# A change to a kernel

A Trainium2 kernel in Tile. Each change is traced through the code before it is run; then its result is given, and at the end why.

## The inputs

From the reference program:

~~~python
kernel_name = 'mk_adj_resnorm_d4_adj_512_239d31'
~~~

The reference program's inputs, by name, type and shape:

~~~text
x: float32 [3327, 512]
adj: int32 [3327, 3327]
L0_gnn_W: float32 [8, 512, 64]
L0_gnn_a1: float32 [8, 64]
L0_gnn_a2: float32 [8, 64]
L1_gnn_W_self: float32 [512, 512]
L1_gnn_b_self: float32 [512]
L1_gnn_W_nb: float32 [512, 512]
L1_gnn_b_nb: float32 [512]
L1_gnn_W_comb: float32 [1024, 512]
L1_gnn_b_comb: float32 [512]
L2_gnn_W_nb: float32 [512, 512]
L2_gnn_b_nb: float32 [512]
L2_gnn_W_line: float32 [512, 512]
L2_gnn_b_line: float32 [512]
L3_gnn_W: float32 [4, 128, 128]
L3_gnn_a: float32 [4, 256]
~~~

## The kernel

This version passes the check below. Parts that the changes do not touch are left out, as marked.

~~~python
from contextlib import ExitStack
import concourse.bass as bass
import concourse.tile as tile
from concourse import mybir
from concourse.masks import make_identity
from concourse._compat import with_exitstack
# ... lines 7 to 12 stand in the diff
U32 = mybir.dt.uint32
I16 = mybir.dt.int16
AF = mybir.ActivationFunctionType
ALU = mybir.AluOpType
AX = mybir.AxisListType
PSUM = bass.MemoryType.PSUM
DRAM = bass.MemoryType.DRAM
P = 128
# ... lines 21 to 26 left out
def general_path(
    ctx: ExitStack,
# ... lines 29 to 40 left out
    l2_w_nb: bass.AP,
    l2_b_nb: bass.AP,
    l2_w_line: bass.AP,
# ... lines 44 to 47 left out
):
    nc = tc.nc
    N, D = x.shape
    NB = (N + P - 1) // P
    NP = NB * P
    LAST = N - (NB - 1) * P
    DC = D // P
    def row(src, n, rows=P):
        return bass.AP(tensor=src.tensor, offset=src.offset, ap=[[0, rows], [1, n]])
    const = ctx.enter_context(tc.tile_pool(name="const", bufs=1))
    dram = ctx.enter_context(tc.tile_pool(name="dram", bufs=1, space=DRAM))
    ident = const.tile([P, P], F32, name="ident")
    make_identity(nc, ident)
    ident_b = const.tile([P, P], BF16, name="ident_b")
    nc.vector.tensor_copy(ident_b, ident)
# ... lines 63 to 72 left out
    if LAST < P:
# ... lines 74 to 103 left out
    def layernorm_store(fin, y, b, dst):
        st = fin.tile([P, 6], F32, name="st")
        nc.vector.bn_stats(st, y)
        mv = fin.tile([P, 2], F32, name="mv")
        nc.vector.bn_aggr(mv, st)
        rs = fin.tile([P, 1], F32, name="rs")
# ... lines 110 to 118 left out
    def columns_to_rows(ps, pool, dst, cols, n):
        for c0 in range(0, n, P):
            k = min(P, n - c0)
            pt = ps.tile([P, P], F32, name="pt_rows", tag="tr")
# ... lines 123 to 126 left out
    def gat(lname, src, dst, H, OUT, load_weights, first):
        FUSED = OUT < P
        M = OUT + 1 if FUSED else OUT
        HM = H * M
        with ExitStack() as lay:
            keep = lay.enter_context(tc.tile_pool(name=lname + "keep", bufs=1))
# ... lines 133 to 143 left out
            with tc.tile_pool(name=lname + "pw", bufs=1) as wp, \
                    tc.tile_pool(name=lname + "px", bufs=3) as xp, \
                    tc.tile_pool(name=lname + "pp", bufs=2, space=PSUM) as ps:
# ... lines 147 to 153 left out
                for b in range(NB):
                    xb = xp.tile([P, D], F32, name="xb")
                    load_block(xb, src, b)
                    pt = ps.tile([P, DC, P], F32, name="pt")
                    for c in range(DC):
                        nc.tensor.transpose(pt[:, c, :], xb[:, c * P:(c + 1) * P], ident)
                    xt = xp.tile([P, DC, P], F32, name="xt")
# ... lines 161 to 178 left out
            with ExitStack() as pa:
                one = pa.enter_context(tc.tile_pool(name=lname + "a1", bufs=1))
                two = pa.enter_context(tc.tile_pool(name=lname + "a2", bufs=2))
# ... lines 182 to 216 left out
            with tc.tile_pool(name=lname + "s", bufs=2) as sp, \
                    tc.tile_pool(name=lname + "sp", bufs=2, space=PSUM) as ps:
# ... lines 219 to 232 left out
            with ExitStack() as pm:
                one = pm.enter_context(tc.tile_pool(name=lname + "m1", bufs=1))
                two = pm.enter_context(tc.tile_pool(name=lname + "m2", bufs=2))
# ... lines 236 to 243 left out
                with tc.tile_pool(name=lname + "cp", bufs=1, space=PSUM) as ps:
# ... lines 245 to 252 left out
                G = 512 // M
                for b0, nb in chunks(7):
                    W = nb * P
# ... lines 256 to 261 left out
                    for h in range(H):
                        ur = two.tile([P, 2, 7 * P], F32, name="ur")
                        for s in range(2):
                            r0 = (h * 2 + s) * NB + b0
                            nc.sync.dma_start(ur[:, s, :W], row(uv_d[r0:r0 + nb, :], W))
                        acc = ps.tile([P, 2, 512], F32, name="acc")
# ... lines 268 to 301 left out
                        for q0 in range(0, nb, G):
                            n = min(G, nb - q0)
                            pt = ps.tile([P, G, M], F32, name="pt", tag="tr")
# ... lines 305 to 322 left out
    def aggregate(lname, src, dst, edge, rrow, load_weights, dense):
        with ExitStack() as lay:
            one = lay.enter_context(tc.tile_pool(name=lname + "1", bufs=1))
            two = lay.enter_context(tc.tile_pool(name=lname + "2", bufs=2))
            three = lay.enter_context(tc.tile_pool(name=lname + "3", bufs=3))
            fin = lay.enter_context(tc.tile_pool(name=lname + "f", bufs=2))
            pa = lay.enter_context(tc.tile_pool(name=lname + "pa", bufs=1, space=PSUM))
            ps = lay.enter_context(tc.tile_pool(name=lname + "ps", bufs=2, space=PSUM))
            weights = load_weights(one, two, ps)
# ... lines 332 to 334 left out
            for b0, nb in chunks(4):
                W = nb * P
# ... lines 337 to 340 left out
                acc = pa.tile([P, DC, 512], F32, name="acc")
# ... lines 342 to 348 left out
                at = two.tile([P, DC, 4 * P], F32, name="at")
                for c in range(DC):
                    nc.vector.tensor_mul(at[:, c, :W], acc[:, c, :W], rr[:, :W])
                xt = two.tile([P, DC, 4 * P], F32, name="xt")
                for c in range(DC):
                    pt = ps.tile([P, 512], F32, name="pt")
# ... lines 355 to 358 left out
    def transposed_weight(one, two, ps, src, name):
        wt = one.tile([P, DC, D], F32, name=name)
        raw = two.tile([P, DC, D], F32, name="raw", bufs=1)
        nc.sync.dma_start(raw, src.rearrange("(c p) d -> p c d", p=P))
        for c in range(DC):
            pt = ps.tile([P, 512], F32, name="pt")
# ... lines 365 to 368 left out
    def l0_weights(wp, xp):
        H, _, OUT = l0_w.shape
# ... lines 371 to 374 left out
        for s, src in enumerate((l0_a1, l0_a2)):
# ... lines 376 to 380 left out
    def l1_weights(one, two, ps):
        ws = one.tile([P, DC, D], F32, name="ws")
        nc.sync.dma_start(ws, l1_w_self.rearrange("(c p) o -> p c o", p=P))
        wn = one.tile([P, DC, D], F32, name="wn")
        nc.sync.dma_start(wn, l1_w_nb.rearrange("(c p) o -> p c o", p=P))
        wc = one.tile([P, 2 * DC, D], F32, name="wc")
# ... lines 387 to 394 left out
    def l1_dense(one, fin, ps, weights, b0, nb, at, xt, xr, dst):
        ws, wn, wc, bc, bs = weights
        W = nb * P
        comb = one.tile([P, 2 * DC, 4 * P], F32, name="comb")
        for s, (w, v) in enumerate(((ws, xt), (wn, at))):
            for o in range(DC):
                pt = ps.tile([P, 512], F32, name="pt")
# ... lines 402 to 405 left out
        for q in range(nb):
            po = ps.tile([P, D], F32, name="po")
            for c in range(2 * DC):
                nc.tensor.matmul(po, comb[:, c, q * P:(q + 1) * P], wc[:, c, :],
# ... lines 410 to 417 left out
    def l2_weights(one, two, ps):
        wn = transposed_weight(one, two, ps, l2_w_nb, "wn")
        wl = transposed_weight(one, two, ps, l2_w_line, "wl")
# ... lines 421 to 424 left out
        return wn, wl, bn, bl
    def l2_dense(one, fin, ps, weights, b0, nb, at, xt, xr, dst):
        wn, wl, bn, bl = weights
        for q in range(nb):
            z = []
            for name, w, bias, v in (("xj", wn, bn, at), ("xi", wl, bl, xt)):
# ... lines 431 to 435 left out
                nc.vector.tensor_add(zz, po, bias)
                nc.vector.scalar_tensor_tensor(zz, zz, SAGE_ALPHA, zz, ALU.mult, ALU.max)
                z.append(zz)
            y = fin.tile([P, D], F32, name="e")
            nc.vector.scalar_tensor_tensor(y, z[0], nonempty[:, b0 + q:b0 + q + 1], z[1], ALU.mult, ALU.add)
# ... lines 441 to 443 left out
    def l3_weights(wp, xp):
        H, K, OUT = l3_w.shape
        Q = OUT // 4
        raw = wp.tile([P, H, 4, Q], F32, name="raw")
        nc.sync.dma_start(raw.rearrange("p h s q -> p h (s q)"), l3_w.rearrange("h p o -> p h o"))
        neg = wp.tile([P, H, 4, Q], F32, name="neg")
        nc.vector.tensor_scalar(neg, raw, -1.0, None, ALU.mult)
        w = wp.tile([P, DC, H, OUT], F32, name="w")
        r, i, j, k = range(4)
        table = (((raw, r), (raw, i), (raw, j), (raw, k)),
                 ((neg, i), (raw, r), (raw, k), (neg, j)),
                 ((neg, j), (neg, k), (raw, r), (raw, i)),
                 ((neg, k), (raw, j), (neg, i), (raw, r)))
        for c in range(4):
            for s in range(4):
                part, at = table[c][s]
                nc.vector.tensor_copy(w[:, c, :, s * Q:(s + 1) * Q], part[:, :, at, :])
        a = wp.tile([P, 2, H, OUT], F32, name="a")
# ... lines 462 to 465 left out
    gat("l3", xs_d[2], out, l3_w.shape[0], l3_w.shape[2], l3_weights, False)
HEAVY = ((0, 9, 14, 120, 9, 3), (9, 18, 14, 120, 9, 3), (18, 27, 14, 120, 9, 3))
CAPS = (0, 19, 15, 13, 11, 10, 10, 9, 9, 8, 8, 7, 7, 7, 7, 7, 6, 6, 6, 6, 6, 6, 6, 6, 5, 5)
SLOTS = (0, 48, 40, 40, 32, 32, 32, 32, 32) + (24,) * 17
# ... lines 470 to 479 stand in the diff
        self.cuts, self.L, self.K, self.rounds, self.at = cuts, L, K, rounds, at
        self.idx = pool.tile([P, L], U32, name=f"idx{name}")
        self.dst = pool.tile([P, L], BF16, name=f"dst{name}")
        self.nmid = pool.tile([P, 1], F32, name=f"nmid{name}")
class Banks:
    def __init__(self, rest, **pools):
        self.rest, self.pools, self.shared = rest, pools, {}
    def tile(self, *args, **kw):
        tag = kw.pop("tag", kw["name"])
# ... lines 489 to 503 stand in the diff
    def __init__(self):
        self.live = []
    def add(self, stages):
        self.live.append(stages)
    def step(self):
        for stages in list(self.live):
            if next(stages, self) is self:
                self.live.remove(stages)
    def drain(self, between=lambda: None):
        while self.live:
            self.step()
            between()
@with_exitstack
def sparse_path(ctx, tc, flag_i, x, adj, l0_w, l0_a1, l0_a2, l1_w_self, l1_b_self, l1_w_nb, l1_b_nb,
                l1_w_comb, l1_b_comb, l2_w_nb, l2_b_nb, l2_w_line, l2_b_line, l3_w, l3_a, out):
    nc = tc.nc
    N, D = x.shape
    NB = (N + P - 1) // P
    NP = NB * P
    LAST = N - (NB - 1) * P
    DC = D // P
    HW = NP // 2
    assert LAST == P - 1 and NB % 2 == 0
    def row(src, n, rows=P):
        return bass.AP(tensor=src.tensor, offset=src.offset, ap=[[0, rows], [1, n]])
    def pool_in(lay, name, bufs=1, **kw):
        return lay.enter_context(tc.tile_pool(name=name, bufs=bufs, reuse_waits="tile", **kw))
    const = pool_in(ctx, "s_const")
    dram = ctx.enter_context(tc.tile_pool(name="s_dram", bufs=1, space=DRAM))
    keep = pool_in(ctx, "s_keep")
    lists = []
    for b in range(NB):
        parts = HEAVY if b == 0 else ((0, SEGMENTS[b], CAPS[b], SLOTS[b], SEGMENTS[b], 1),)
        total = parts[-1][1]
        lists.append([])
        for q, (s0, s1, L, K, n, rounds) in enumerate(parts):
            cuts = [int(NP * ((s0 + (s1 - s0) * s / n) / total) ** 2) // 2 * 2 for s in range(n + 1)]
            cuts = [c for i, c in enumerate(cuts) if i in (0, n) or c >= 8 * rounds]
            lists[b].append(EdgeList(keep, f"{b}_{q}", cuts, L, K, rounds, sum(map(len, lists)) - 0))
# ... lines 543 to 555 left out
    def iota(name, n, dtype, step, base, mult, pool=const):
        t = pool.tile([P, n], dtype, name=name)
        nc.gpsimd.iota(t, pattern=[[step, n]], base=base, channel_multiplier=mult,
                       allow_small_or_imprecise_dtypes=True)
        return t
    ident = const.tile([P, P], F32, name="s_ident")
    make_identity(nc, ident)
    ones = const.tile([P, P], F32, name="s_ones")
    nc.gpsimd.memset(ones, 1.0)
    place = iota("place", LMAX * P, I16, 1, 0, 0)
# ... lines 566 to 572 left out
    before = const.tile([P, P], F32, name="before")
# ... lines 574 to 577 left out
    step = const.tile([P, P], F32, name="step")
# ... lines 579 to 584 left out
    H0, _, OUT0 = l0_w.shape
    H3, _, OUT3 = l3_w.shape
    ROWS = N + 2
    t0_d = dram.tile([ROWS, H0 * (OUT0 + 2)], F32, name="t0_d")
    t1_d = dram.tile([ROWS, 3 * D], BF16, name="t1_d")
    z1_d = dram.tile([NP, D], F32, name="z1_d")
    t2_d = dram.tile([ROWS, 3 * D], BF16, name="t2_d")
    t3_d = dram.tile([ROWS, H3 * (OUT3 + 2)], F32, name="t3_d")
    def rows_of(b):
        return [(0, P)] if b < NB - 1 else [(0, 112), (112, LAST)]
    def store(dst_d, b, t, shift=0):
        for p0, p1 in rows_of(b):
            nc.sync.dma_start(dst_d[shift + b * P + p0:shift + b * P + p1, :], t[p0:p1])
    def load(t, src_d, b):
        if b == NB - 1:
            nc.gpsimd.memset(t[96:P, :], 0.0)
        for p0, p1 in rows_of(b):
            nc.sync.dma_start(t[p0:p1], src_d[b * P + p0:b * P + p1, :])
    def transposed(pool, ps, src, xsum=None, b=0):
        pt = ps.tile([P, DC, P], F32, name="pt", tag="tr")
        for c in range(DC):
            nc.tensor.transpose(pt[:, c, :], src[:, c * P:(c + 1) * P], ident)
        xt = pool.tile([P, DC, P], F32, name="xt")
        if xsum is None:
            nc.scalar.copy(xt, pt)
            return xt
        n = LAST if b == NB - 1 else P
        for c in range(DC):
            nc.scalar.activation(xt[:, c, :n], pt[:, c, :n], AF.Identity, accum_out=xsum[:, c, b:b + 1])
        if n < P:
            nc.scalar.copy(xt[:, :, n:], pt[:, :, n:])
        return xt
    def times(ps, xt, w):
        po = ps.tile([P, D], F32, name="po")
        for c in range(DC):
            nc.tensor.matmul(po, xt[:, c, :], w[:, c], start=c == 0, stop=c == DC - 1)
        return po
    def moments(fin, y):
        st = fin.tile([P, 6], F32, name="st")
        nc.vector.bn_stats(st, y)
        mv = fin.tile([P, 2], F32, name="mv")
        nc.vector.bn_aggr(mv, st)
        return mv
    def rstd(fin, mv):
        for _ in range(AHEAD):
            yield
        rs = fin.tile([P, 1], F32, name="rs")
        nc.gpsimd.tensor_scalar(rs, mv[:, 1:2], EPS, 1.0, ALU.add, ALU.mult)
        nc.gpsimd.tensor_tensor(rs, rs, mhalf, ALU.pow)
        yield
        return rs
    def root(fin, mv):
        r0 = fin.tile([P, 1], F32, name="r0")
        nc.scalar.activation(r0, mv[:, 1:2], AF.Sqrt, bias=eps)
        yield
        nc.vector.reciprocal(r0, r0)
        rs = fin.tile([P, 1], F32, name="rs")
        nc.vector.scalar_tensor_tensor(rs, mv[:, 1:2], EPS, r0, ALU.add, ALU.mult)
        nc.vector.scalar_tensor_tensor(rs, rs, -0.5, r0, ALU.mult, ALU.mult)
        nc.vector.scalar_tensor_tensor(rs, rs, 1.5, r0, ALU.add, ALU.mult)
        return rs
    def pieces(t3, t, src=None):
        src = t if src is None else src
        nc.scalar.copy(t3[:, 0], src)
        yield
        nc.vector.tensor_sub(t, src, t3[:, 0])
        yield
        nc.scalar.copy(t3[:, 1], t)
        yield
# ... lines 654 to 659 stand in the diff
            nc.gpsimd.memset(ab[1][:, HW - 1:], 0)
        def fetch(b):
            ab = abs_[b % len(abs_)]
            for s in range(2):
# ... lines 664 to 669 left out
        def masks(b, ab):
            ms = []
            for s in range(2):
                m = m0[:, s * HW:(s + 1) * HW] if b == 0 else big.tile([P, HW], BF16, name="m", bufs=2)
                nc.scalar.activation(m, ab[s], AF.Sign, accum_out=half[:, s, b:b + 1])
                ms.append(m)
# ... lines 676 to 678 left out
        for b in range(NB):
            ab = fetch(b + 1) if b + 1 < NB else None
            val = big.tile([P, NP], U16, name="val")
# ... lines 682 to 684 left out
            if many:
                nc.vector.tensor_add(deg[:, b:b + 1], half[:, 0, b:b + 1], half[:, 1, b:b + 1])
                lone = mid.tile([P, 1], F32, name="lone")
                nc.vector.tensor_scalar(lone, deg[:, b:b + 1], 0.0, None, ALU.is_equal)
            for q, l in enumerate(lists[b]):
                L, K, cuts, rounds, a = l.L, l.K, l.cuts, l.rounds, l.at
# ... lines 691 to 695 left out
                cand = mid.tile([P, n, 8], F32, name="cand")
                for s in range(len(cuts) - 1):
# ... lines 698 to 703 left out
                    if s == (len(cuts) - 1) // 2:
                        if q == 0 and ab is not None:
# ... lines 706 to 708 left out
                sl = mid.tile([P, K + 1], F32, name="sl")
# ... lines 710 to 715 left out
                some = mid.tile([P, K], F32, name="some")
# ... lines 717 to 736 left out
                W = K + 2
                G = min(SPAN, 512 // W)
# ... lines 739 to 763 left out
    def groups():
        for b in range(NB):
            at = 0
            for l in lists[b]:
                n = -(-l.L // GROUP)
                c0 = 0
# ... lines 770 to 783 left out
    def select(pool, which, c0, g, dtype=F32, s=None):
# ... lines 785 to 789 left out
    class Gat:
        def __init__(self, name, table, H, OUT, w, wa, k):
            self.table, self.H, self.OUT, self.w, self.wa, self.k = table, H, OUT, w, wa, k
            self.M = OUT + 2
            self.fall = keep.tile([P, 3 * H, NB], F32, name=name + "fall")
            self.own = keep.tile([P, 3, 2 * H, NB], BF16, name=name + "own")
            self.xsum = keep.tile([P, DC, NB], F32, name=name + "xsum")
# ... lines 797 to 802 left out
        def write(self, b, pool, pw, pf):
            H, OUT = self.H, self.OUT
            tb = pool.tile([P, H, self.M], F32, name="tg")
# ... lines 806 to 811 left out
        def finish(self, pool, ps):
            H, OUT = self.H, self.OUT
# ... lines 814 to 822 left out
            pt = ps.tile([P, DC, P], F32, name="ptm", tag="tr")
            nc.tensor.transpose(pt[:2 * H, 0, :], mx, ident)
            mc = pool.tile([2 * H, 1], F32, name="mc")
            nc.vector.tensor_reduce(mc, pt[:2 * H, 0, :], AX.X, ALU.max)
            dg = pool.tile([2 * H, 2 * H], F32, name="dgm")
            nc.vector.tensor_scalar(dg, ident[:2 * H, :2 * H], mc, None, ALU.mult)
            pb = ps.tile([P, 512], F32, name="pb", tag="tr")
# ... lines 830 to 833 left out
            nc.vector.tensor_scalar(mean[:, :, OUT + 1], bc[0:1, :H], GAT_ALPHA, None, ALU.mult)
            for r in range(2):
                nc.sync.dma_start(self.table[r:r + 1, :], mean.rearrange("p h m -> p (h m)"))
# ... lines 837 to 839 left out
            nc.vector.scalar_tensor_tensor(sh, sh, GAT_ALPHA, sh, ALU.mult, ALU.max)
# ... lines 841 to 843 left out
            nc.vector.scalar_tensor_tensor(v, f1, GAT_ALPHA, sh, ALU.mult, ALU.subtract)
            for _ in pieces(self.own, self.fall[:, H:, :]):
                pass
            sp = pool.tile([P, H], F32, name="sp")
            nc.vector.tensor_add(sp, bc[:, :H], bc[:, H:])
            mxs = pool.tile([P, 1], F32, name="mxs")
            nc.vector.tensor_reduce(mxs, sp, AX.X, ALU.max)
            nc.vector.tensor_scalar(spread[:, self.k:self.k + 1], mxs, RANGE, None, ALU.is_gt)
        def group(self, item, pools, accs, done, sall=None):
            b, l, c0, g, at = item
            ring, sp, pacc, pone = pools
            H, OUT, M = self.H, self.OUT, self.M
            hh = H // 2
            G = gather(ring, self.table, l, c0, g)
            far = sp.tile([P, GROUP * P], I16, name="far")
            nc.scalar.activation(far[:, :g * P], place[:, c0 * P:(c0 + g) * P], AF.Abs, bias=l.nmid, scale=2.0)
            yield
            have = kept(sall, b, at, g)
            ds = sp.tile([P, GROUP * P], BF16, name="ds")
            nc.vector.tensor_scalar(ds[:, :g * P], far[:, :g * P], dgs[:, l.at:l.at + 1], None, ALU.is_lt)
            yield
            pe = pone.tile([P, GROUP, 2, H], F32, name="pe")
            for c in range(g):
                for k in range(3):
                    nc.tensor.matmul(pe[:, c], ds[:, c * P:(c + 1) * P], self.own[:, k, :, b],
                                     start=k == 0, stop=k == 2)
            yield
            sc = sp.tile([P, GROUP, 2, H], F32, name="sc")
            Gh = G.rearrange("p c (h m) -> p c h m", m=M)
            nc.vector.tensor_tensor(sc[:, :g], pe[:, :g], Gh[:, :, :, OUT:].rearrange("p c h s -> p c s h"), ALU.add)
            nc.vector.tensor_tensor(sc[:, :g, 0], sc[:, :g, 0], sc[:, :g, 1], ALU.max)
            w = pone.tile([P, GROUP, H], F32, name="w")
            nc.scalar.activation(w[:, :g], sc[:, :g, 0], AF.Exp)
            nc.scalar.activation(Gh[:, :, :, OUT], sc[:, :g, 0], AF.Exp)
            if have is None:
# ... lines 879 to 885 stand in the diff
                                 w[:, :g].rearrange("p c (h o) -> p (c h) o", o=1).to_broadcast([P, g * H, OUT]))
            yield
            if at == 0:
                accs[b] = [pacc.tile([P, hh, M], F32, name="acc") for s in range(2)]
            for c in range(g):
                for s in range(2):
                    nc.tensor.matmul(accs[b][s], S[:, c, :], G[:, c, s * hh * M:(s + 1) * hh * M],
                                     start=at + c == 0, stop=at + c == chunks_of[b] - 1)
            ring.done()
            if at + g == chunks_of[b]:
                done(b, accs.pop(b))
        def summed(self, fin, acc, xb):
            H, OUT = self.H, self.OUT
# ... lines 899 to 901 left out
            for s in range(2):
                nc.vector.tensor_scalar(rden[:, s], acc[s][:, :, OUT:OUT + 1], 1e-30, None, ALU.max)
            nc.vector.reciprocal(rden, rden)
            for s in range(2):
                nc.vector.tensor_mul(h[:, s], acc[s][:, :, :OUT], rden[:, s].to_broadcast([P, hh, OUT]))
# ... lines 907 to 912 left out
            mv = moments(fin, e)
            rs = yield from rstd(fin, mv)
            return e, mv, rs
# ... lines 916 to 919 left out
                nc.vector.tensor_mul(pr, w[:, c], a[:, s])
                nc.vector.tensor_reduce(wa[:, c, s * H:(s + 1) * H], pr, AX.X, ALU.add)
    wpool = pool_in(ctx, "s_w")
    bias1 = wpool.tile([P, D], F32, name="bias1")
# ... lines 924 to 950 stand in the diff
        g0 = Gat("g0", t0_d, H0, OUT0, w0, wa0, 0)
        next(made)
        score_weights(wa0, xp, w0, a0, H0, OUT0)
        def projection(b):
            load(xres[b], x, b)
            yield
            xt = transposed(xp, ps, xres[b], g0.xsum, b)
            yield
            pw, pf = g0.products(ps, xt)
# ... lines 960 to 966 stand in the diff
            bs = wp.tile([P, 2 * DC, 1], F32, name="bs")
            with nc.allow_non_contiguous_dma(reason="two small biases"):
                nc.sync.dma_start(bs[:, :DC, 0], l1_b_self.rearrange("(c p) -> p c", p=P))
                nc.sync.dma_start(bs[:, DC:, 0], l1_b_nb.rearrange("(c p) -> p c", p=P))
            for s, (src, o) in enumerate(((l1_w_self, wx), (l1_w_nb, wn))):
                for i in range(DC):
                    raw = xp.tile([P, D], F32, name="raw")
                    nc.sync.dma_start(raw, src[i * P:(i + 1) * P, :])
                    yield
                    rt = transposed(xp, ps, raw)
                    yield
                    po = times(ps, rt, wc[:, s * DC:(s + 1) * DC, :])
                    nc.scalar.copy(o[:, i, :], po)
            pb = ps.tile([P, D], F32, name="po")
            for k in range(2 * DC):
                bb = wp.tile([P, P], F32, name="bb", bufs=2)
                nc.vector.tensor_copy(bb, bs[:, k].to_broadcast([P, P]))
# ... lines 984 to 997 stand in the diff
                    nc.vector.scalar_tensor_tensor(m0, so_far, KEEP, m0, ALU.is_le, ALU.mult)
                for c0 in range(0, NB, 8):
                    g = min(8, NB - c0)
                    yield
                    pt = banks.tile([P, 8, P], BF16, name="lp")
                    for c in range(g):
                        nc.tensor.transpose(pt[:, c, :], m0[:, (c0 + c) * P:(c0 + c + 1) * P], ident16)
                    nc.scalar.activation(o[:, c0:c0 + g, :], pt[:, :g, :], AF.Identity, saturate=False)
        ready, whole = -1, True
        def more(n=1):
            nonlocal ready, whole
            for k in range(n):
                b = next(made, None)
                whole = b is not None or ready == NB - 1
                ready = ready if b is None else b
        fused = Stages()
        for t in range(NB):
            work.add(projection(t))
            work.step()
# ... lines 1017 to 1020 left out
                fused.add(first_rows())
            fused.step()
        work.drain(more)
        fused.drain(more)
# ... lines 1025 to 1033 stand in the diff
    def layer0(b, acc):
        work.add(layer0_end(b, acc))
    def layer0_end(b, acc):
# ... lines 1037 to 1043 stand in the diff
        t3 = fin.tile([P, 3, D], BF16, name="t3", bufs=2)
# ... lines 1045 to 1054 stand in the diff
            more()
        work.add(g0.group(item, pools, accs, layer0))
# ... lines 1057 to 1063 stand in the diff
    nc.vector.tensor_add(deg, half[:, 0, :], half[:, 1, :])
    nc.vector.tensor_scalar(rdeg, deg, 1.0, None, ALU.max)
# ... lines 1066 to 1086 stand in the diff
            G = gather(ring, table, l, c0, g)
            yield
            S = select(sp, l.dst, c0, g, BF16, kept(sall, b, at, g))
        yield
# ... lines 1091 to 1128 stand in the diff
            y = fin.tile([P, D], F32, name="e")
            nc.vector.scalar_tensor_tensor(y, acc, rdeg[:, b:b + 1], zb, ALU.mult, ALU.add)
            nc.vector.tensor_add(y, y, bias1)
            nc.vector.scalar_tensor_tensor(y, y, 0.0, xres[b], ALU.max, ALU.add)
            mv = moments(fin, y)
            rs = yield from root(fin, mv)
            x2 = xres[b]
            scaled(x2, y, mv, rs)
            yield
            xt = transposed(xts, ps, x2)
            yield
            po = times(ps, xt, wn2)
            yield
# ... lines 1142 to 1182 stand in the diff
        w3 = wp.tile([P, DC, H3, OUT3], F32, name="w3")
        wa3 = wp.tile([P, DC, 2 * H3], F32, name="wa3")
        g3 = Gat("g3", t3_d, H3, OUT3, w3, wa3, 1)
        def score_parts():
            Q = OUT3 // 4
            raw3 = wp.tile([P, H3, 4, Q], F32, name="raw3")
            nc.sync.dma_start(raw3.rearrange("p h s q -> p h (s q)"), l3_w.rearrange("h p o -> p h o"))
            a3 = wp.tile([P, 2, H3, OUT3], F32, name="a3")
            for s in range(2):
# ... lines 1192 to 1197 stand in the diff
                    o, src = w3[:, c, :, s * Q:(s + 1) * Q], raw3[:, :, abs(part), :]
                    if part < 0:
                        nc.scalar.mul(o, src, -1.0)
                    else:
# ... lines 1202 to 1210 stand in the diff
            nc.scalar.mul(y, acc, rnear if b == 0 else rdeg[:, b:b + 1])
            yield
            nc.vector.scalar_tensor_tensor(y, y, SAGE_ALPHA, y, ALU.mult, ALU.max)
            nc.vector.tensor_add(y, y, xres[b])
            mv = moments(fin, y)
            rs = yield from root(fin, mv)
            scaled(xres[b], y, mv, rs)
            yield
            xt = transposed(fin, ps, xres[b], g3.xsum, b)
            yield
# ... lines 1221 to 1244 stand in the diff
            bad = fin.tile([P, 2, NL], F32, name="bad")
            nc.vector.memset(bad, 0.0)
            n0 = len(HEAVY)
            found = fin.tile([P, NB], F32, name="found")
            nc.vector.tensor_copy(found[:, 1:], cnt[:, n0:])
            nc.vector.tensor_reduce(found[:, 0:1], cnt[:, :n0], AX.X, ALU.add)
            nc.vector.tensor_tensor(bad[:, 0, :NB], deg, found, ALU.not_equal)
            nc.vector.tensor_add(bad[:, 1, :], starts, dgs)
            room = fin.tile([P, NL], F32, name="room")
            for ls in lists:
                for l in ls:
                    nc.gpsimd.memset(room[:, l.at:l.at + 1], float(l.L * P))
            yield
            nc.vector.tensor_tensor(bad[:, 1, :], bad[:, 1, :], room, ALU.is_gt)
            tot = fin.tile([P, 2], F32, name="tot")
            nc.vector.tensor_reduce(tot[:, 0:1], bad, AX.XY, ALU.add)
            nc.vector.tensor_reduce(tot[:, 1:2], spread, AX.X, ALU.add)
            nc.vector.tensor_add(tot[:, 0:1], tot[:, 0:1], tot[:, 1:2])
            yield
# ... lines 1264 to 1274 stand in the diff
    pool = ctx.enter_context(tc.tile_pool(name="flagp", bufs=1))
    flag_i = pool.tile([1, 1], I32, name="flag_i")
    sparse_path(tc, flag_i, *args)
    again = nc.values_load(flag_i[0:1, 0:1], min_val=0, max_val=1 << 20)
# ... lines 1279 to 1284 left out
def kernel(**inputs):
# ... lines 1286 to 1292 left out
    for name in _INS:
        a = _np.ascontiguousarray(inputs[name])
        arrays[f"in_{name}_dram"] = a
        args.append(nc.dram_tensor(f"in_{name}_dram", a.shape, _mybir.dt.from_np(a.dtype), kind="ExternalInput").ap())
    for i, (shape, dtype) in enumerate(_OUTS):
        dt = _mybir.dt.from_np(_np.dtype(dtype))
        args.append(nc.dram_tensor(f"out_{i}_dram", shape, dt, kind="ExternalOutput").ap())
# ... lines 1300 to 1304 left out
~~~

## The check

Each version is built for the chip and then run in the instruction-level simulator with its race detector on. The run must end, and the outputs must be finite and agree with the reference within bounds. A version can fail by a data race, a semaphore race, a deadlock, NaN or inf, wrong values, a read of memory that it has not written, or a refusal by the build. The simulator fills memory that was never written with NaN and refuses most reads of bytes that still belong to an earlier tile. Tile gives a tile its slot at its first write; tiles of one tag take their slots in the order in which the code first writes them, while other ready work may be reordered; a deadlock over slots is found when the kernel is built.

## Change 1, to the kernel above

~~~diff
--- before.py
+++ after.py
@@ -7,6 +7,7 @@
 F32 = mybir.dt.float32
 BF16 = mybir.dt.bfloat16
 FP8 = mybir.dt.float8e4
+F32R = mybir.dt.float32r
 I32 = mybir.dt.int32
 I8 = mybir.dt.int8
 U16 = mybir.dt.uint16
@@ -470,10 +471,11 @@
 SEGMENTS = (0, 16, 12, 10, 9, 8, 8, 8, 7, 7, 7, 7, 7, 6, 6, 6, 6, 6, 6, 6, 6, 6, 6, 6, 6, 6)
 GROUP = 4
 SPAN = 10
-LATE = 4
+LATE = 10
 AHEAD = 2
-EARLY = 12
-L0RING = 22
+LATE0 = 16
+RING = 22 * 528
+MORE = 3072
 RANGE = 60.0
 class EdgeList:
     def __init__(self, pool, name, cuts, L, K, rounds, at):
@@ -489,15 +491,17 @@
         tag = self.shared.get(tag, tag)
         return self.pools.get(tag, self.rest).tile(*args, tag=tag, **kw)
 class Ring:
-    def __init__(self, pool, n, width, dtype):
-        self.n, self.at, self.live = n, 0, []
-        self.t = pool.tile([P, n, width], dtype, name="gt")
+    def __init__(self, width, *tiles):
+        self.parts = [t[:, :t.shape[1] // width * width].rearrange("p (n w) -> p n w", w=width) for t in tiles]
+        self.part, self.at, self.live = 0, 0, []
     def take(self, g):
-        at = self.at if self.at + g <= self.n else 0
-        self.at = at + g
-        assert all(at + g <= a or a + n <= at for a, n in self.live)
-        self.live.append((at, g))
-        return self.t[:, at:at + g, :]
+        if self.at + g > self.parts[self.part].shape[1]:
+            self.part, self.at = (self.part + 1) % len(self.parts), 0
+        part, at = self.part, self.at
+        self.at += g
+        assert all(part != q or at + g <= a or a + n <= at for q, a, n in self.live)
+        self.live.append((part, at, g))
+        return self.parts[part][:, at:at + g, :]
     def done(self):
         self.live.pop(0)
 class Stages:
@@ -654,6 +658,10 @@
         nc.vector.tensor_sub(t3[:, 2], t, t3[:, 1])
     def scaled(o, y, mv, rs):
         nc.vector.tensor_scalar(o, y, mv[:, 0:1], rs, ALU.subtract, ALU.mult)
+    def scaled_by_act(o, y, fin, mv, rs):
+        nm = fin.tile([P, 1], F32, name="nm")
+        nc.vector.scalar_tensor_tensor(nm, mv[:, 0:1], -1.0, rs, ALU.mult, ALU.mult)
+        nc.scalar.activation(o, y, AF.Identity, bias=nm, scale=rs)
     def structure(big, mid, ps, m0):
         abs_ = [[big.tile([P, HW], I32, name=f"ab{k}{s}") for s in range(2)] for k in range(1)]
         for ab in abs_:
@@ -879,7 +887,7 @@
                 S = select(sp, l.dst, c0, g)
             else:
                 S = sp.tile([P, GROUP, P], F32, name="sel")
-                nc.scalar.copy(S[:, :g], have)
+                nc.scalar.activation(S[:, :g], have, AF.Identity)
             yield
             Gc = G.rearrange("p c (h m) -> p (c h) m", m=M)
             nc.vector.tensor_mul(Gc[:, :, :OUT], Gc[:, :, :OUT],
@@ -924,27 +932,32 @@
     row0 = wpool.tile([P, NB, P], FP8, name="row0")
     near0 = wpool.tile([P, NB, P], FP8, name="near0")
     xres = [wpool.tile([P, D], F32, name=f"xres{b}") for b in range(NB)]
-    lay = ExitStack()
-    big = pool_in(lay, "l0big")
+    lay, listlay, wxlay = ExitStack(), ExitStack(), ExitStack()
+    rows = pool_in(ctx, "s_rows").tile([P, RING], F32, name="gt")
+    big = pool_in(listlay, "l0big")
+    def lent(n, dtype=F32):
+        nonlocal free
+        at, free = free, free + n * mybir.dt.size(dtype) // 4
+        return rows[:, at:free].bitcast(dtype)
+    free = 0
     code = iota("code", NP, U16, 1, 2, 0, big)
-    mid = pool_in(lay, "l0mid")
-    wlay = pool_in(lay, "l1w")
-    wx = wlay.tile([P, DC, D], F32, name="wx")
-    wn = wlay.tile([P, DC, D], F32, name="wn1")
+    mid = pool_in(listlay, "l0mid")
+    wx = pool_in(wxlay, "l1wx", side="right").tile([P, DC, D], F32, name="wx")
+    wn = pool_in(lay, "l1wn", side="right").tile([P, DC, D], F32, name="wn1")
     work = Stages()
     with ExitStack() as pro:
-        wp = pool_in(pro, "l0pw")
-        xp = pool_in(pro, "l0px", 2)
+        wp = pool_in(pro, "l0pw", side="right")
+        xp = pool_in(pro, "l0px", 2, side="right")
         ps2 = pool_in(pro, "l0pp2", 2, space=PSUM)
         ps1 = pool_in(pro, "l0pp1", 1, space=PSUM)
         ps = Banks(ps1, po=ps2, tr=ps2)
         banks = Banks(ps1, pv=ps2)
-        m0 = wp.tile([P, NP], BF16, name="m0")
+        m0 = lent(NP, BF16)
         made = structure(big, mid, banks, m0)
-        w0 = wp.tile([P, DC, H0, OUT0], F32, name="w0")
+        w0 = lent(DC * D).rearrange("p (c h o) -> p c h o", c=DC, h=H0)
         for c in range(DC):
             nc.sync.dma_start(w0[:, c], l0_w[:, c * P:(c + 1) * P, :].rearrange("h p o -> p h o"))
-        a0 = wp.tile([P, 2, H0, OUT0], F32, name="a0")
+        a0 = lent(2 * D).rearrange("p (s h o) -> p s h o", s=2, h=H0)
         for s, src in enumerate((l0_a1, l0_a2)):
             nc.sync.dma_start(a0[:, s].rearrange("p h o -> p (h o)"), row(src, H0 * OUT0))
         wa0 = wp.tile([P, DC, 2 * H0], F32, name="wa0")
@@ -960,7 +973,7 @@
             yield
             g0.write(b, xp, pw, pf)
         def fused_weights():
-            wc = wp.tile([P, 2 * DC, D], F32, name="wc")
+            wc = lent(2 * DC * D).rearrange("p (c o) -> p c o", o=D)
             nc.sync.dma_start(wc, l1_w_comb.rearrange("(c p) o -> p c o", p=P))
             bc = wp.tile([P, D], F32, name="bcomb")
             nc.sync.dma_start(bc, row(l1_b_comb, D))
@@ -984,14 +997,14 @@
                 nc.tensor.matmul(pb, bb, wc[:, k, :], start=k == 0, stop=k == 2 * DC - 1)
             nc.vector.tensor_add(bias1, pb, bc)
         def first_rows():
-            zero = wp.tile([1, 3 * D], BF16, name="zero")
+            zero = lent(3 * D, BF16)[0:1, :]
             nc.gpsimd.memset(zero, 0.0)
             for r in range(2):
                 nc.sync.dma_start(t1_d[r:r + 1, :], zero)
                 nc.sync.dma_start(t2_d[r:r + 1, :], zero)
             ident16 = wp.tile([P, P], BF16, name="ident16")
             nc.vector.tensor_copy(ident16, ident)
-            so_far = wp.tile([P, NP], I16, name="so_far")
+            so_far = lent(NP, I16)
             nc.vector.tensor_tensor_scan(so_far, m0, m0, 0.0, ALU.add, ALU.bypass)
             for o in (row0, near0):
                 if o is near0:
@@ -1025,9 +1038,9 @@
         g0.finish(xp, ps)
         while not whole:
             more()
-    pools = (Ring(pool_in(lay, "l0g"), L0RING, H0 * (OUT0 + 2), F32), pool_in(lay, "l0s", 2),
+    pools = (Ring(H0 * (OUT0 + 2), rows), pool_in(lay, "l0s", 2, side="right"),
              pool_in(lay, "l0pa", 4, space=PSUM), pool_in(lay, "l0p1", 1, space=PSUM))
-    fin = pool_in(lay, "l0f")
+    fin = pool_in(lay, "l0f", side="right")
     ps = pools[3]
     banks.rest, banks.pools, banks.shared = ps, {}, dict(lp="tr", pv="po")
     accs, xin = {}, {}
@@ -1037,7 +1050,7 @@
         yield
         x1 = xres[b]
         e, mv, rs = yield from g0.summed(fin, acc, x1)
-        scaled(x1, e, mv, rs)
+        scaled_by_act(x1, e, fin, mv, rs)
         xt = transposed(fin, ps, x1)
         yield
         tb = fin.tile([P, D], F32, name="tb", bufs=2)
@@ -1045,10 +1058,25 @@
         for _ in pieces(t3, tb, times(ps, xt, wn)):
             pass
         store(t1_d, b, t3.rearrange("p s d -> p (s d)"), 2)
+        if b >= NB - LATE0:
+            return
         yield
         zb = fin.tile([P, D], F32, name="tb", bufs=2)
         nc.scalar.copy(zb, times(ps, xt, wx))
         store(z1_d, b, zb)
+    wn2 = None
+    def transposed_weights():
+        for src, o in ((l2_w_nb, wn2), (l2_w_line, wl2)):
+            for k in range(DC):
+                raw = rawp.tile([P, D], F32, name="raw")
+                nc.sync.dma_start(raw, src[k * P:(k + 1) * P, :])
+                yield
+                yield
+                pt = ps.tile([P, DC, P], F32, name="pt", tag="tr")
+                for c in range(DC):
+                    nc.tensor.transpose(pt[:, c, :], raw[:, c * P:(c + 1) * P], ident)
+                nc.scalar.copy(o[:, :, k * P:(k + 1) * P], pt)
+    w2lay = ExitStack()
     for item in groups():
         b = item[0]
         while ready < b:
@@ -1057,7 +1085,15 @@
         more()
         work.step()
         more()
-    assert ready == NB - 1
+        if ready == NB - 1 and wn2 is None:
+            listlay.close()
+            extra = pool_in(ctx, "s_more").tile([P, MORE], F32, name="gx")
+            sp = pool_in(ctx, "s_sel", 3)
+            wp = pool_in(w2lay, "l2w")
+            wn2 = wp.tile([P, DC, D], F32, name="wn2")
+            wl2 = wp.tile([P, DC, D], F32, name="wl2")
+            rawp = pool_in(lay, "l2raw", 2)
+            work.add(transposed_weights())
     work.drain()
     lay.close()
     ctx.enter_context(tc.manual_schedule())
@@ -1066,21 +1102,22 @@
     nc.vector.tensor_scalar(rnear, rdeg[:, 0:1], KEEP, None, ALU.min)
     nc.vector.reciprocal(rdeg, rdeg)
     nc.vector.reciprocal(rnear, rnear)
-    def mean_items():
+    def first_items():
         for c0 in range(0, NB, GROUP):
             yield 0, None, c0, min(GROUP, NB - c0), c0
+    def other_items():
         for item in groups():
             if item[0] > 0:
                 yield item
-    def mean_group(item, table, whole0, ring, sp, pacc, accs, done, sall=None):
+    def mean_group(item, table, whole0, done, sall=None):
         b, l, c0, g, at = item
         n = NB if b == 0 else chunks_of[b]
         if b == 0:
             G = ring.take(g)
             for c in range(g):
-                rows = LAST if c0 + c == NB - 1 else P
+                m = LAST if c0 + c == NB - 1 else P
                 r0 = 2 + (c0 + c) * P
-                (nc.gpsimd if c0 < EARLY else nc.sync).dma_start(G[:rows, c, :], table[r0:r0 + rows, :])
+                nc.gpsimd.dma_start(G[:m, c, :], table[r0:r0 + m, :])
             S = whole0[:, c0:c0 + g, :]
             yield
         else:
@@ -1091,38 +1128,38 @@
         if at == 0:
             accs[b] = pacc.tile([P, D], F32, name="acc")
         for c in range(g):
-            rows = LAST if b == 0 and c0 + c == NB - 1 else P
+            m = LAST if b == 0 and c0 + c == NB - 1 else P
             for k in range(3):
-                nc.tensor.matmul(accs[b], S[:rows, c, :], G[:rows, c, k * D:(k + 1) * D],
+                nc.tensor.matmul(accs[b], S[:m, c, :], G[:m, c, k * D:(k + 1) * D],
                                  start=at + c + k == 0, stop=k == 2 and at + c == n - 1)
         ring.done()
         if at + g == n:
             done(b, accs.pop(b))
+    ends = Stages()
+    def both():
+        work.step()
+        ends.step()
+    ring = Ring(3 * D, rows.bitcast(BF16), extra.bitcast(BF16))
+    mlay = ExitStack()
+    pacc = pool_in(mlay, "l1pa", 2, space=PSUM)
+    summed2 = []
     with ExitStack() as lay:
-        ring, sp = Ring(pool_in(lay, "l1g"), 19, 3 * D, BF16), pool_in(lay, "l1s", 3)
         fin = pool_in(lay, "l1f", 2)
-        wp = pool_in(lay, "l2w")
-        wn2 = wp.tile([P, DC, D], F32, name="wn2")
-        wl2 = wp.tile([P, DC, D], F32, name="wl2")
+        wp = pool_in(lay, "l2b")
         bn = wp.tile([P, D], F32, name="bn")
         nc.sync.dma_start(bn, row(l2_b_nb, D))
         bl = wp.tile([P, D], F32, name="bl")
         nc.sync.dma_start(bl, row(l2_b_line, D))
-        pacc, ps = pool_in(lay, "l1pa", 2, space=PSUM), pool_in(lay, "l1ps", 2, space=PSUM)
-        xts = pool_in(lay, "l1xt", LATE + 2)
-        late = []
-        def transposed_weights():
-            for src, o in ((l2_w_nb, wn2), (l2_w_line, wl2)):
-                for k in range(DC):
-                    raw = fin.tile([P, D], F32, name="raw")
-                    nc.sync.dma_start(raw, src[k * P:(k + 1) * P, :])
-                    yield
-                    pt = ps.tile([P, DC, P], F32, name="pt", tag="tr")
-                    for c in range(DC):
-                        nc.tensor.transpose(pt[:, c, :], raw[:, c * P:(c + 1) * P], ident)
-                    nc.scalar.copy(o[:, :, k * P:(k + 1) * P], pt)
-        def layer1(b, acc):
-            work.add(layer1_end(b, acc))
+        ps = pool_in(lay, "l1ps", 2, space=PSUM)
+        xts = pool_in(lay, "l1xt", 4)
+        early, late, stored = list(range(NB - LATE0, NB)), [], set()
+        def self_part(b):
+            yield
+            xt = transposed(xts, ps, xres[b])
+            yield
+            zb = fin.tile([P, D], F32, name="tb")
+            nc.scalar.copy(zb, times(ps, xt, wx))
+            store(z1_d, b, zb)
         def layer1_end(b, acc):
             yield
             zb = xin.pop(b)
@@ -1142,41 +1179,48 @@
             tb = fin.tile([P, D], F32, name="tb")
             nc.vector.tensor_add(tb, po, bn)
             t3 = fin.tile([P, 3, D], BF16, name="t3")
-            own = own_part(b, xt)
             if b < NB - LATE:
-                work.add(own)
+                ends.add(own_part(b, xt))
             else:
-                late.append(own)
+                late.append(b)
             yield from pieces(t3, tb)
             store(t2_d, b, t3.rearrange("p s d -> p (s d)"), 2)
-        def own_part(b, xt):
-            yield
+            stored.add(b)
+        def own_part(b, xt=None):
+            yield
+            if xt is None:
+                xt = transposed(xts, ps, xres[b])
+                yield
             po = times(ps, xt, wl2)
             yield
             xi = fin.tile([P, D], F32, name="xi")
             nc.vector.tensor_add(xi, po, bl)
             nc.vector.scalar_tensor_tensor(xi, xi, SAGE_ALPHA, xi, ALU.mult, ALU.max)
             nc.vector.tensor_add(xres[b], xi, xres[b])
-        work.add(transposed_weights())
-        for item in mean_items():
-            b, at = item[0], item[4]
-            if at == 0:
-                xin[b] = fin.tile([P, D], F32, name="zb", bufs=3)
-                load(xin[b], z1_d, b)
-            work.add(mean_group(item, t1_d, row0, ring, sp, pacc, accs, layer1))
-            work.step()
-        while work.live:
-            work.step()
-            if late and len(late) + len(work.live) < LATE + 2:
-                work.add(late.pop(0))
-        for own in late:
-            work.add(own)
-        work.drain()
+        for items in (first_items(), other_items()):
+            for item in items:
+                b, at = item[0], item[4]
+                if at == 0:
+                    assert b not in early
+                    xin[b] = fin.tile([P, D], F32, name="zb", bufs=3)
+                    load(xin[b], z1_d, b)
+                work.add(mean_group(item, t1_d, row0, lambda b, acc: ends.add(layer1_end(b, acc))))
+                if early:
+                    ends.add(self_part(early.pop(0)))
+                both()
+        items = list(first_items())
+        while items or late or work.live or ends.live:
+            if items and all(k in stored for k in range(items[0][2], items[0][2] + items[0][3])):
+                work.add(mean_group(items.pop(0), t2_d, near0, lambda b, acc: summed2.append((b, acc))))
+            if late and len(items) < 7:
+                ends.add(own_part(late.pop(0)))
+            both()
+    w2lay.close()
+    wxlay.close()
     sall = pool_in(ctx, "s_all").tile([P, first[NB], P], FP8, name="sall")
     with ExitStack() as lay:
-        ring, sp = Ring(pool_in(lay, "l2g"), 20, 3 * D, BF16), pool_in(lay, "l2s", 3)
         fin = pool_in(lay, "l2f", 2)
-        pacc, ps2 = pool_in(lay, "l2pa", 2, space=PSUM), pool_in(lay, "l2p2", 2, space=PSUM)
+        ps2 = pool_in(lay, "l2p2", 2, space=PSUM)
         ps1 = pool_in(lay, "l2p1", 1, space=PSUM)
         ps = Banks(ps1, po=ps2)
         wp = pool_in(lay, "l3w")
@@ -1192,6 +1236,7 @@
                 nc.sync.dma_start(a3[:, s], bass.AP(tensor=l3_a.tensor, offset=l3_a.offset + s * OUT3,
                                                     ap=[[0, P], [2 * OUT3, H3], [1, OUT3]]))
             yield
+            yield
             for c, parts in enumerate(((0, 1, 2, 3), (-1, 0, 3, -2), (-2, -3, 0, 1), (-3, 2, -1, 0))):
                 yield
                 for s, part in enumerate(parts):
@@ -1202,9 +1247,7 @@
                         nc.vector.tensor_copy(o, src)
             yield
             score_weights(wa3, wp, w3, a3, H3, OUT3)
-        work.add(score_parts())
-        def layer2(b, acc):
-            work.add(layer2_end(b, acc))
+        ends.add(score_parts())
         def layer2_end(b, acc):
             yield
             y = fin.tile([P, D], F32, name="e")
@@ -1221,24 +1264,27 @@
             pw, pf = g3.products(ps, xt)
             yield
             g3.write(b, fin, pw, pf)
-        for item in mean_items():
-            work.add(mean_group(item, t2_d, near0, ring, sp, pacc, accs, layer2, sall))
-            work.step()
-        work.drain()
+        for item in other_items():
+            work.add(mean_group(item, t2_d, near0, lambda b, acc: ends.add(layer2_end(b, acc)), sall))
+            both()
+            if summed2 and len(ends.live) < 2:
+                ends.add(layer2_end(*summed2.pop()))
+        while work.live or ends.live:
+            both()
+        assert not summed2
         g3.finish(fin, ps)
+    mlay.close()
     with ExitStack() as lay:
-        pools = (Ring(pool_in(lay, "l3g"), 28, H3 * (OUT3 + 2), F32), pool_in(lay, "l3s", 3),
+        pools = (Ring(H3 * (OUT3 + 2), rows, extra), pool_in(lay, "l3s", 3),
                  pool_in(lay, "l3pa", 4, space=PSUM), pool_in(lay, "l3p1", 2, space=PSUM))
         fin = pool_in(lay, "l3f", 2)
         def layer3(b, acc):
-            work.add(layer3_end(b, acc))
+            ends.add(layer3_end(b, acc))
         def layer3_end(b, acc):
             yield
             e, mv, rs = yield from g3.summed(fin, acc, xres[b])
             o = fin.tile([P, D], F32, name="o")
-            nm = fin.tile([P, 1], F32, name="nm")
-            nc.vector.scalar_tensor_tensor(nm, mv[:, 0:1], -1.0, rs, ALU.mult, ALU.mult)
-            nc.scalar.activation(o, e, AF.Identity, bias=nm, scale=rs)
+            scaled_by_act(o, e, fin, mv, rs)
             store(out, b, o)
         def verdict():
             yield
@@ -1264,11 +1310,12 @@
             pt = pools[3].tile([P, GROUP, 2, H3], F32, name="pe")
             nc.tensor.matmul(pt[0:1, 0, 0, 0:1], tot[:, 0:1], ones[:, 0:1], start=True, stop=True)
             nc.vector.tensor_copy(flag_i, pt[0:1, 0, 0, 0:1])
-        work.add(verdict())
+        ends.add(verdict())
         for item in groups():
             work.add(g3.group(item, pools, accs, layer3, sall))
-            work.step()
-        work.drain()
+            both()
+        while work.live or ends.live:
+            both()
 @with_exitstack
 def kernel_body(ctx: ExitStack, tc: tile.TileContext, *args):
     nc = tc.nc
~~~

### Trace

1. Hunks in order.
 - `F32R` is added and used by no shown line. `LATE` becomes 10; `LATE0 = 16`, `RING = 22 * 528` and `MORE = 3072` are new.
 - `Ring` cuts slots out of existing tiles, in parts, instead of allocating its own.
 - `scaled_by_act` is new: `nm` in `fin`, then a ScalarE Identity with bias and scale. The `S` copy becomes an Identity activation.
 - The tile `rows` is lent out through `lent` for `m0`, `w0`, `a0`, `wc`, `zero`, `so_far`. Pools split over `lay`, `listlay`, `wxlay` and sides.
 - Layer 0 stores `z1_d` only for b < NB - 16. `transposed_weights` moves into layer 0, after `listlay.close()`.
 - `mean_items` splits in two. `mean_group` uses shared `ring`, `sp`, `pacc`; end work goes to a second `Stages`, `ends`.
 - Layer 1 adds `self_part`, shrinks `xts` to 4 buffers, and runs block 0 of layer 2 early into `summed2`.
 - Layer 2: one more `yield` in `score_parts`; `summed2` is consumed inside the loop. Layer 3: ring over `rows` and `extra`, `ends` for the end work.

2. Sizes. `SEGMENTS` has 26 entries, so NB = 26 and NP = 3328. 528 = H0*(OUT0+2), and `a0` needs H0*OUT0 = D, so D = 512 and DC = 4. Lent words: `m0` 1664, `w0` 2048, `a0` 1024, `wc` 4096, `zero` 768, `so_far` 1664, in all 11264. `RING` is 11616, so every lent slice is inside the tile.

3. Does the ring overwrite lent data still needed? `work.drain(more)` and `fused.drain(more)` finish the projections, `fused_weights` and `first_rows` before `pools = (Ring(H0 * (OUT0 + 2), rows), ...)`. `m0` is used as a mask only under `if b == 0`. Later gathers write the same tile `rows`, so the accesses meet as hazards of one tile. Closed by those drains.

4. Ring assertion. In bf16, `rows` gives 23232 // 1536 = 15 slots and `extra` gives 6144 // 1536 = 4. Groups of 4 take 0, 4, 8, then part 1 at 0, then part 0 again. `mean_group` takes at trip i and calls `ring.done()` at trip i+2, older stages first, so at most two older groups are live at a take. No overlap. `Gat.group` has four yields and 22 slots in `rows`: three older groups and one new fit.

5. Pool nesting. Left side: `s_rows`, then `l0big`, `l0mid`, closed by `listlay.close()` before `s_more`, `s_sel`, `l2w`, `l2raw` open. Right side: `l1wx`, `l1wn`, `l0s`, `l0f`; `lay.close()` removes the last three in reverse. `w2lay.close()` comes after the left-side layer 1 SBUF pools are gone. The nesting is consistent. What `structure` does after its last yielded block is left out.

6. `z1_d` for blocks 10 to 25. `self_part(b)` is added one per trip for trips 0 to 15, and stores two trips later. `load(xin[b], z1_d, b)` for b = 10 comes well after trip 17, because block 0 alone takes 7 trips and block 1 takes 5. `assert b not in early` also guards it. The writer precedes the reader.

7. `xts` with 4 buffers, under `manual_schedule`. Block 0: the last `first_items` group is added at trip 6, its matmuls run at trip 8, `layer1_end(0)` writes `xt` at trip 11, and `own_part` reads it at trip 15. Meanwhile one `self_part` tile is written per trip and read on the next. Live at once: block 0's tile and at most two others. Would strict rotation lock? The fourth following tile, at trip 14, would land on block 0's slot. Slots come from a free pool, and the earlier `self_part` tiles are already released by then, so a free one exists. `tb` with 2 buffers has block 0's tile for trips 13 to 16 and one short-lived other, which fits the same way. No certain deadlock.

8. Early near0 groups. They start only when `all(k in stored ...)` holds, and `stored.add(b)` follows `store(t2_d, ...)`. The read follows its writer in the code. The accumulator sits in one of two `pacc` slots until `layer2_end(0)` reads it.

9. Layer 2 start: who writes `w3` and `wa3` before `g3.products(ps, xt)`? The layer 1 loop ends with `ends.live` empty and `summed2` holding block 0. Then `ends.add(score_parts())`. Trip 0: `both()` runs `score_parts` to its first `yield`. Then `if summed2 and len(ends.live) < 2` sees length 1, so `layer2_end(0)` is added at once, behind `score_parts`.

10. Trips by hand, `score_parts` first in each:
 - Trip 1: the added second `yield`; `layer2_end` reaches its opening `yield`.
 - Trip 2: the c = 0 `yield`; `nc.scalar.mul(y, acc, rnear ...)`, yield.
 - Trip 3: c = 0 body, c = 1 yield; moments and the Sqrt of `root`, yield.
 - Trip 4: c = 1 body; `scaled`, yield.
 - Trip 5: c = 2 body; `xt = transposed(fin, ps, xres[b], g3.xsum, b)`, yield.
 - Trip 6: c = 3 body, then the `yield` after the loop; `pw, pf = g3.products(ps, xt)`.
 - Trip 7: `score_weights(wa3, wp, w3, a3, H3, OUT3)`.

11. So at trip 6 `w3` is complete, but `wa3` is not: its only shown writer is the `score_weights` call of trip 7, whose visible line is `nc.vector.tensor_reduce(wa[:, c, s * H:(s + 1) * H], pr, AX.X, ALU.add)`. The body of `products` is left out. However, `Gat` keeps `wa` as `self.wa`, `products` takes only `ps` and `xt`, and it returns the pair `pw, pf`, the second being the score product. For g0 the code calls `score_weights(wa0, ...)` before any projection, as that requires.

12. Can anything restore the order? `ctx.enter_context(tc.manual_schedule())` is in force, and even a tracked schedule makes a read depend only on writes traced earlier. The write of trip 7 is traced after the read, so it becomes a later overwrite, not the producer. `wa3` is a fresh tile of `l3w` with no earlier write: a read of memory never written. Without the added `yield`, `score_weights` would fall on trip 6, ahead of `products` in the same `ends.step()`.

13. Remaining places. `assert not summed2` holds after the pop at trip 0. `acc` of block 0 is read at trip 2, before block 2 needs its slot at trip 7. Layer 3 width slots split over two parts, and the live groups fit. `scaled_by_act` has legal ScalarE operands: a Trainium skill page (ScalarE) gives scale and bias as per-partition pointer operands.

14. Weighing: the read of `wa3` one trip before its write is fixed by the generator order on every run. Slot pressure in `xts` and `tb` is only possible under a rotation that the free pool does not use. The forecast is a read of unwritten memory in block 0's layer 2 end, with NaN or a slot refusal as other faces of the same fault.

Verdict before the run: it reads memory that it has not written, or goes out of bounds (chance of passing: 6 in 100).

### Result

The version read memory that it had not written, or went out of bounds.

~~~text
RuntimeError: Attempt to read data for sbuf tensor wa3_10975 (id: 1517) accessed memory that's potentially conflicting with
  - xt_10894 (line 611, id: 1508)
~~~

## Trying a fix

Steps 10 to 12 found this fault. The refused read is of `wa3_10975`, id 1517; the bytes still belong to `xt_10894`, id 1508, allocated at line 611 in `transposed`. The second `yield` of `score_parts` is the fault; `score_weights` must run before `g3.products`.

~~~diff
--- before.py
+++ after.py
@@ -1237,5 +1237,4 @@
                                                     ap=[[0, P], [2 * OUT3, H3], [1, OUT3]]))
             yield
-            yield
             for c, parts in enumerate(((0, 1, 2, 3), (-1, 0, 3, -2), (-2, -3, 0, 1), (-3, 2, -1, 0))):
                 yield
~~~

With one `yield` fewer, `score_weights` runs on trip 6. `score_parts` stands first in `ends.live`, so its writes of `wa3` precede the `products` call of block 0 in that same step. No tile or slot is added, and the early summation of block 0 stays. The margin is only the order within one step. The remaining risk is a second fault in layer 3, which the refused read may have hidden, or a race there. Chance of passing: 86 in 100.

The patched version passed the check.

The pass confirms that the removed `yield` was the fault, and nothing beyond it failed; the patched version was not run on a chip. The patch cures: the write now precedes the read in program order. It gives up one trip between the load of `raw3` and its first use. Another place is `if summed2 and len(ends.live) < 2:`, which could admit block 0 only after `score_parts` has ended. It has a cost: block 0's `acc` would keep one of the two `pacc` slots past trip 7, where block 2 first writes its own while block 1 still holds the other.

## Why change 1 failed

A read depends only on writes traced before it; the code's order decides that, with or without `manual_schedule`. In the passing kernel `score_parts` was added before the loop, and block 0 first had to go through seven groups of `near0`, so its end work came later.

On a chip the matmul would take stale bytes for block 0's scores; not run.

The trace in hindsight. The forecast was right, with the right cause: steps 9 to 12 decided it, and the trips recount as given.

Step 4 says "`Gat.group` has four yields" and "three older groups". The printed code has five: after `far`, `ds`, `pe`, the selection of `S`, and the `tensor_mul`. So four older groups can be live at a take; with the new one that is 20 of 22 slots, and the assertion still holds for groups of four.

Step 11 rested on the left-out body of `products`; the message, by naming `wa3`, settles it. The pass of the patched version leaves the doubts of step 7 without a fault.

To carry over. When work that was delayed by a long loop is started early beside a generator that prepares its weights, count the yields of both up to the write and the first read, from the trip at which each starts; where the two fall in one step, the order of the live list decides. A limit on the number of live stages does not order them.
